# A change to a kernel

A Trainium2 kernel in raw Bass. Each change is traced through the code before it is run; then its result is given, and at the end why.

## The inputs

The reference program's inputs, by name, type and shape:

~~~text
x: float32 [2708, 256]
adj: float32 [2708, 2708]
L0_gnn_gat_W: float32 [3, 256, 256]
L0_gnn_gat_a: float32 [3, 512, 1]
L0_gnn_edge_Wih: float32 [768, 256]
L0_gnn_edge_Whh: float32 [768, 256]
L0_gnn_edge_bih: float32 [768]
L0_gnn_edge_bhh: float32 [768]
L0_gnn_node_Wih: float32 [768, 256]
L0_gnn_node_Whh: float32 [768, 256]
L0_gnn_node_bih: float32 [768]
L0_gnn_node_bhh: float32 [768]
L0_ffn_Wr: float32 [256, 8]
L0_ffn_br: float32 [8]
L0_ffn_W1: float32 [8, 256, 512]
L0_ffn_b1: float32 [8, 512]
L0_ffn_W2: float32 [8, 512, 256]
L0_ffn_b2: float32 [8, 256]
L0_ffn_gamma: float32 [256]
L0_ffn_beta: float32 [256]
~~~

## The kernel

This version passes the check below. Parts that the changes do not touch are left out, as marked.

~~~python
from contextlib import ExitStack
import concourse.bass as bass
from concourse import mybir
P = 128
N = 2708
D = 256
KD = D // P
NT = (N + P - 1) // P
NP = NT * P
HEADS = 3
NC2 = 2 * HEADS
ALPHA = 0.2
# ... lines 13 to 15 left out
F = 512
FT = F // P
TOP_K = 2
CAPACITY = float(-(-N * 5 // (4 * E)))
GB = 4
NG = (NT + GB - 1) // GB
GSIZE = [min(GB, NT - GB * g) for g in range(NG)]
CH = GB * P
NCH = NG
LAST = NCH - 1
# ... lines 26 to 35 left out
        self.eng, self.sem, self.n = eng, sem, 0
# ... lines 37 to 40 left out
def build(nc, x_in, adj_t, adj_n, diag_in, ident_in, notid_in, gat_wt_in, gat_w_in, gat_a_in,
          gru_w_in, gru_b_in, wr_in, br_in, w1_in, b1_in, w2_in, b2_in, gamma_in, beta_in, out):
    s_dram = nc.dram_tensor("supportT_scratch", (P, KD, NP), F32, kind="Internal").ap()
    es_dram = nc.dram_tensor("attentionT_scratch", (P, KD, NP), F32, kind="Internal").ap()
    h_dram = nc.dram_tensor("normedT_scratch", (P, KD, NP), F32, kind="Internal").ap()
    eminus_dram = nc.dram_tensor("eminus_scratch", (HEADS, NP), F32, kind="Internal").ap()
    with ExitStack() as keep:
        def sb(name, shape, dt, ctx=keep):
            return ctx.enter_context(nc.sbuf_tensor(name, shape, dt))
        ident = sb("ident", [P, P], F32)
        eps = sb("eps", [P, 1], F32)
# ... lines 52 to 57 stand in the diff
                ident=ident, eps=eps,
                notid=sb("notid", [P, P], F32, graph),
                h_mov=sb("h_mov", [P, NT, 2 * D], F32R, graph),
                logit=sb("logit", [P, HEADS, NP], F32, graph),
                a_ring=a_ring,
                neg=sb("neg", [P, NT], F32, graph),
                negtot=sb("negtot", [P, 1], U32, graph),
            )
            with ExitStack() as sums:
# ... lines 67 to 79 stand in the diff
    chain(dve.tensor_tensor(mean, st[:, :, 1], st[:, :, 4], ALU.add))
    chain(dve.tensor_scalar(mean, mean, 0.5, None, ALU.mult))
    chain(dve.tensor_tensor(tmp, st[:, :, 1], st[:, :, 4], ALU.subtract))
# ... lines 83 to 89 stand in the diff
    with ExitStack() as ctx:
        def sb(name, shape, dt):
            return ctx.enter_context(nc.sbuf_tensor(name, shape, dt))
        def sem(name):
            return ctx.enter_context(nc.semaphore(name))
        x = sb("n_x", [P, NT, D], F32)
        st = sb("n_st", [P, NT, 6], F32)
        mean = sb("n_mean", [P, NT], F32)
        var = sb("n_var", [P, NT], F32)
        tmp = sb("n_tmp", [P, NT], F32)
        rstd = sb("n_rstd", [P, NT], F32)
# ... lines 101 to 120 left out
        tr_done = sem("n_tr_done")
        hT_done = sem("n_hT_done")
# ... lines 123 to 129 stand in the diff
            for c in range(len(XC) - 1):
                sp.dma_start(x[:, XC[c]:XC[c + 1], :],
                             x_in[XC[c]:XC[c + 1]].rearrange("t p d -> p t d")).then_inc(x_here[c], 16)
            sp.wait_ge(x_here[-1], 16)
            sp.dma_start(sh["a_ring"][:, 0], adj_t[0]).then_inc(adj_t_here, 16)
            sp.wait_ge(adj_t_here, 16)
            sp.dma_start(sh["a_ring"][:, 1], adj_t[1]).then_inc(adj_t_here, 16)
        @block.gpsimd
        def _(pool):
            pool.memset(sh["ones"][:], 1.0).then_inc(consts_set, 1)
            pool.memset(sh["eps"][:], LN_EPS).then_inc(consts_set, 1)
            pool.memset(up[:], 0.0).then_inc(consts_set, 1)
            pool.memset(um[:], 1.0).then_inc(consts_set, 1)
            def store(p, u):
                pool.wait_ge(hT_done, p + 1)
                pool.dma_start(h_dram[:, :, bass.ds(p * 2 * P, 2 * P)], hT[:, u]).then_inc(hT_out[u], 16)
            with pool.Fori(0, PAIRS // 2) as i:
# ... lines 147 to 154 stand in the diff
            act.dma_start(sh["notid"][:], notid_in).then_inc(consts_here, 16)
            act.dma_start(gwt[:], gat_wt_in).then_inc(consts_here, 16)
            act.dma_start(ga[:], gat_a_in).then_inc(consts_here, 16)
            act.wait_ge(var_done, 1)
            act.wait_ge(consts_set, 4)
            act.activation(tmp[:], var[:], ACT.Sqrt, bias=eps_of(sh)).then_inc(std_done, 1)
            act.wait_ge(wa_ready, 1)
            act.copy(wa[:], psV[:]).then_inc(wa_copied, 1)
            def high(p, u):
                act.wait_ge(h_done, p + 1)
                act.copy(h_mov[:, bass.ds(2 * p, 2), 0:D], h[:, u]).then_inc(hi_done, 1)
            def hT_copy(p, u, i):
                act.wait_ge(tr_done, p + 1)
                if not isinstance(i, int) or i:
                    act.wait_ge(u_done, p - 1)
                    act.wait_ge(hT_out[u], 16 * i)
                act.copy(hT[:, u], psT[:, u].rearrange("p (t k n) -> p k t n", t=2, k=KD)).then_inc(hT_done, 1)
# ... lines 172 to 182 left out
        def _(dve):
            chain = Chain(dve, dve_step)
# ... lines 185 to 231 left out
        def _(pe):
# ... lines 233 to 262 left out
            with pe.Fori(1, PAIRS // 2) as i:
                turn(2 * i + 1, 1)
                turn(2 * i + 2, 0)
# ... lines 266 to 272 stand in the diff
        def sb(name, shape, dt):
            return ctx.enter_context(nc.sbuf_tensor(name, shape, dt))
        def sem(name):
            return ctx.enter_context(nc.semaphore(name))
# ... lines 277 to 280 left out
        half = sb("s_half", [P, D], F32)
# ... lines 282 to 286 left out
        eminus = sb("s_eminus", [HEADS, NP], F32)
# ... lines 288 to 298 left out
        sum_done = sem("s_sum_done")
        e_done = sem("s_e_done")
# ... lines 301 to 310 stand in the diff
            for u in range(2):
                sp.wait_ge(masks_done, NT - 1 + u)
                sp.wait_ge(lo_done, NT - 1 + u)
                if u:
                    sp.wait_ge(adj_here, 16)
                sp.dma_start(a_ring[:, u], adj_n[u]).then_inc(adj_here, 16)
        @block.gpsimd
        def _(pool):
# ... lines 319 to 325 stand in the diff
        def _(act):
            def split(t, u):
                act.wait_ge(diag_off, t + 1)
                if not isinstance(t, int) or t >= 2:
                    act.wait_ge(mains_done, t - 1)
                act.copy(hi[:, u], a_ring[:, u]).then_inc(hi_done, 1)
            def load(t, u):
                act.wait_ge(a_here, 16 * t)
                act.wait_ge(lo_done, t - 1)
                act.wait_ge(masks_done, t - 1)
                act.dma_start(a_ring[:, u], adj_t[t]).then_inc(a_here, 16)
            def halves(t, u):
# ... lines 338 to 340 left out
                act.copy(half[:], psS[:, u, D:2 * D]).then_inc(half_done, 1)
            def results(t):
                act.wait_ge(posts_done, t + 1)
                if not isinstance(t, int) or t:
                    act.wait_ge(sT_out, 16 * t)
                act.copy(sT[:], psT[:, 0:D].rearrange("p (k n) -> p k n", k=KD)).then_inc(sT_done, 1)
# ... lines 347 to 361 left out
            with act.Fori(1, NT // 2 - 2) as i:
# ... lines 363 to 366 left out
            turn(NT - 1, 1, False, False)
            halves(NT - 1, 1)
# ... lines 369 to 375 stand in the diff
                dve.wait_ge(a_here, 16 * (t + 1))
                d = a_ring[:, u, bass.ds(t * P, P)]
                dve.tensor_tensor(d, d, notid[:], ALU.mult).then_inc(diag_off, 1)
                dve.wait_ge(diag_off, t + 1)
                if not isinstance(t, int) or t >= 2:
                    dve.wait_ge(mains_done, t - 1)
                dve.tensor_scalar(pos[:, u], a_ring[:, u], 0.0, None, ALU.is_gt)
                dve.tensor_scalar(ngt[:, u], a_ring[:, u], 0.0, None, ALU.is_lt).then_inc(masks_done, 1)
                dve.wait_ge(hi_done, t + 1)
                dve.tensor_tensor(lo[:, u], a_ring[:, u], hi[:, u].bitcast(F32), ALU.subtract).then_inc(lo_done, 1)
            def post(t, u):
# ... lines 387 to 389 left out
                dve.tensor_reduce(e0[:], psE[:, u, 0:3 * NC2].rearrange("p (q c) -> p c q", q=3), AX.X,
                                  ALU.add).then_inc(sum_done, 1)
                dve.tensor_copy(neg[:, bass.ds(t, 1)], psE[:, u, 3 * NC2:3 * NC2 + 1])
                dve.wait_ge(sum_done, t + 1)
                dve.scalar_tensor_tensor(e1[:], e0[:], ALPHA, e0[:], ALU.mult, ALU.max).then_inc(e_done, 1)
                dve.wait_ge(half_done, t + 1)
                dve.tensor_tensor(s[:], psS[:, u, 0:D], half[:], ALU.add).then_inc(s_done, 1)
# ... lines 397 to 409 left out
            dve.tensor_reduce(negsum[:], neg[:], AX.X, ALU.add).then_inc(neg_here, 1)
# ... lines 411 to 413 left out
        def _(pe):
# ... lines 415 to 445 left out
            with pe.Fori(1, NT // 2 - 1) as i:
                main(2 * i + 1, 1, lambda: post(2 * i))
                main(2 * i + 2, 0, lambda: post(2 * i + 1))
            main(NT - 1, 1, lambda: post(NT - 2))
            post(NT - 1)
# ... lines 451 to 457 stand in the diff
    TR = 3
    SPI = 2 * HEADS
# ... lines 460 to 466 left out
    with ExitStack() as ctx:
        def sb(name, shape, dt):
            return ctx.enter_context(nc.sbuf_tensor(name, shape, dt))
        def sem(name):
            return ctx.enter_context(nc.semaphore(name))
        w_nat = sb("a_w", [P, SPI, NP], F32)
        mask = sb("a_mask", [P, NP], BF16)
# ... lines 474 to 476 left out
        gw = sb("a_gw", [P, HEADS, KD, 2 * D], F32R)
        gw_raw = w_nat[:, SPI - 1, 0:HEADS * KD * D].rearrange("p (h k d) -> p h k d", h=HEADS, k=KD)
# ... lines 479 to 496 left out
        gw_hi = sem("a_gw_hi")
        gw_lo = sem("a_gw_lo")
        diag_off = sem("a_diag_off")
        mask_done = sem("a_mask_done")
# ... lines 501 to 515 left out
        gT_lo_done = sem("a_gT_lo_done")
        proj_done = sem("a_proj_done")
        ehalf_done = sem("a_ehalf_done")
# ... lines 519 to 525 stand in the diff
            if not isinstance(v, int) or v > 0:
                eng.wait_ge(s, v)
        def later(i, k, by):
            return i + (k + by) // SPI, (k + by) % SPI
        def loop(eng, body):
            body(0, False)
            with eng.Fori(1, ITERS - 1) as i:
# ... lines 533 to 535 left out
        def _(sp):
            sp.wait_ge(w_pool, 2 * NT)
            sp.wait_ge(w_dve, NT)
            for g in range(2):
                sp.dma_start(landing(a_ring, g, 0, KD, 3 * D), gru_w_in[g]).then_inc(gru_w_here[g], 16)
        @block.gpsimd
        def _(pool):
            def weights(i, k):
                if k % HEADS == HEADS - 1:
                    return
                pool.wait_ge(exp_done, SPI * i + k + 1)
                w = w_nat[:, k]
                pool.tensor_tensor(w, w, a_ring[:, k // HEADS], ALU.mult).then_inc(w_pool, 1)
            def store(t):
                pool.wait_ge(esT_done, t + 1)
                pool.dma_start(es_dram[:, :, bass.ds(t * P, P)], esT[:]).then_inc(esT_out, 16)
            def body(i, last):
                for k in range(SPI):
                    if not (last and k + EE >= SPI):
                        weights(*later(i, k, EE))
                    if k % HEADS == HEADS - 1 and (k > HEADS or not isinstance(i, int) or i):
                        store(2 * i + k // HEADS - 1)
            pool.wait_ge(w_pool, 1)
# ... lines 559 to 572 stand in the diff
                    at_least(act, rare_here, 16 * s)
                    at_least(act, tr_done, NG * (s - SPI + 2))
                    act.dma_start(w_nat[:, (k + 1) % SPI],
                                  eminus_dram[k % HEADS:k % HEADS + 1, :].to_broadcast([P, NP])).then_inc(rare_here, 16)
            def exps(i, k, half):
                s = SPI * i + k
                if half == 0:
# ... lines 580 to 599 left out
            def gT_half(s):
                act.wait_ge(gt_done, s + 1)
                at_least(act, proj_done, s)
                act.copy(gT_hi[:], psG[:, 0:D]).then_inc(gT_hi_done, 1)
# ... lines 604 to 611 left out
            def load(t, u):
                act.wait_ge(a_here, 16 * t)
                act.wait_ge(w_pool, 2 * (t - 1))
                act.wait_ge(w_dve, t - 1)
                act.dma_start(a_ring[:, u], adj_n[t]).then_inc(a_here, 16)
# ... lines 617 to 652 left out
            es_half(NT - 1)
            esT_copy(NT - 1)
# ... lines 655 to 664 stand in the diff
                d = a_ring[:, u, bass.ds(t * P, P)]
                dve.tensor_tensor(d, d, notid[:], ALU.mult).then_inc(diag_off, 1)
            def masks(i, u):
# ... lines 668 to 670 left out
                dve.tensor_scalar(mask[:], a_ring[:, u], 0.0, NEG_INF, ALU.is_equal, ALU.mult).then_inc(mask_done, 1)
            def logits(i, k, half):
                s = SPI * i + k
                c = slice(half * HALF, (half + 1) * HALF)
                if half == 0:
# ... lines 676 to 681 stand in the diff
                if half:
                    ins.then_inc(logits_done, 1)
            def maximum(i, k):
                s = SPI * i + k
                with dve.If(has_negatives > 0):
                    dve.wait_ge(rare_here, 16 * (s + 1))
                    for half in range(2):
# ... lines 689 to 696 left out
                dve.tensor_scalar(nmx[:, k:k + 1], mx[:, k, 0:1], mx[:, k, 1:2], -1.0, ALU.max,
                                  ALU.mult).then_inc(nmx_done, 1)
            def weights(i, k, half):
                if half == 0:
                    dve.wait_ge(exp_done, SPI * i + k + 1)
                c = slice(half * HALF, (half + 1) * HALF)
                w = w_nat[:, k, c]
                ins = dve.tensor_tensor(w, w, a_ring[:, k // HEADS, c], ALU.mult)
                if half:
                    ins.then_inc(w_dve, 1)
            def lo_group(i, k, gi):
# ... lines 708 to 711 left out
                dve.tensor_tensor(wt_lo[:, slot, 0:n], psW[:, (k * NG + gi) % TR, 0:n],
                                  wt_hi[:, slot, 0:n].bitcast(F32), ALU.subtract).then_inc(lo_done, 1)
# ... lines 714 to 767 left out
            masks(0, 0)
            for k in range(LE):
# ... lines 770 to 775 stand in the diff
            diagonal(0, 1)
            masks(0, 1)
# ... lines 778 to 782 left out
        def _(pe):
# ... lines 784 to 807 left out
            def g_transposes(s):
                pe.wait_ge(g_done, s + 1)
                at_least(pe, gT_lo_done, s)
                for c in range(KD):
                    last = pe.transpose(psG[:, c * P:(c + 1) * P], g[:, c * P:(c + 1) * P], ident[:])
                last.then_inc(gt_done, 1)
# ... lines 814 to 819 stand in the diff
                    pe.matmul(psX[:], gT_hi[:, c * P:(c + 1) * P], gw[:, hd, c, :],
                              start=(hd == 0 and c == 0), stop=False)
                    last = pe.matmul(psX[:, 0:D], gT_lo[:, c * P:(c + 1) * P], gw[:, hd, c, 0:D],
# ... lines 823 to 830 left out
            def body(i, last):
                for k in range(SPI):
# ... lines 833 to 835 left out
                    for gi in range(NG):
# ... lines 837 to 841 left out
                            es_transposes(2 * i + k // HEADS - 1)
                        if gi == 2 and before:
# ... lines 844 to 850 stand in the diff
            g_transposes(STEPS - 1)
            project(STEPS - 1, SPI - 1)
# ... lines 853 to 859 stand in the diff
        def sb(name, shape, dt):
            return ctx.enter_context(nc.sbuf_tensor(name, shape, dt))
        def sem(name):
            return ctx.enter_context(nc.semaphore(name))
        x = sb("r_x", [P, NT, D], F32)
        diag = sb("r_diag", [P, NT], F32)
        w_raw = [landing(a_ring, g, 0, KD, 3 * D) for g in range(2)]
# ... lines 867 to 870 left out
        raw = sb("r_raw", [P, 2, 3, KD, CH], F32)
# ... lines 872 to 881 left out
        total = sb("r_total", [P, KD, CH], F32)
# ... lines 883 to 892 left out
        raw_here = sem("r_raw_here")
        att_here = sem("r_att_here")
# ... lines 895 to 911 left out
        def positive(eng, s, v):
            if not isinstance(v, int) or v > 0:
                eng.wait_ge(s, v)
        def chunks(eng, body):
            body(0, WIDTHS[0])
            with eng.Fori(1, LAST) as c:
                body(c, CH)
# ... lines 919 to 926 stand in the diff
            sp.wait_ge(w_here[3], 16)
            sp.dma_start(x[:], x_in.rearrange("t p d -> p t d")).then_inc(x_here, 16)
        @block.scalar
        def _(act):
            def load(c, w):
                positive(act, raw_here, 32 * c)
                positive(act, att_here, 16 * c)
                positive(act, mix_done, UNITS * (c - 1))
                for m, (src, here) in enumerate(((s_dram, raw_here), (h_dram, raw_here), (es_dram, att_here))):
                    act.dma_start(raw[:, c % 2, m, :, 0:w], src[:, :, bass.ds(c * CH, w)]).then_inc(here, 16)
            def split(c, w, sources=range(3)):
                positive(act, n_ready, UNITS * (c - 1))
                for m in sources:
                    if m == 0:
                        act.wait_ge(raw_here, 32 * (c + 1))
                    if m == 2:
                        act.wait_ge(att_here, 16 * (c + 1))
                    act.copy(v_hi[:, c % 2, m, :, 0:w], raw[:, c % 2, m, :, 0:w]).then_inc(v_hi_done, 1)
            def unit(c, u, w):
# ... lines 946 to 949 left out
                act.activation(r[:, u % 2, 0:w], psR[:, u % 2, 0:w], ACT.Sigmoid,
                               bias=brz[:, g, f:f + 1]).then_inc(r_done, 1)
                act.wait_ge(z_ready, k + 1)
                act.activation(z[:, u % 2, 0:w], psZ[:, u % 2, 0:w], ACT.Sigmoid,
                               bias=brz[:, g, KD + f:KD + f + 1]).then_inc(z_done, 1)
                act.wait_ge(t2_done, k + 1)
# ... lines 956 to 962 stand in the diff
            split_weights(0)
            split_weights(1)
            split(0, WIDTHS[0], (0, 1))
            act.wait_ge(brz_done, 1)
            def body(c, w):
                first = isinstance(c, int) and c == 0
# ... lines 969 to 1001 left out
        def _(dve):
# ... lines 1003 to 1052 left out
            def body(c, w, nxt):
                first = isinstance(c, int) and c == 0
# ... lines 1055 to 1072 left out
        def _(pe):
# ... lines 1074 to 1101 left out
            def body(c, w):
                first = isinstance(c, int) and c == 0
# ... lines 1104 to 1117 left out
def ffn_stage(nc, ident, eps, a_ring, x1, stats, wr_in, br_in, w1_in, b1_in, w2_in, b2_in,
              gamma_in, beta_in, out):
    WIDTHS = [CH] * (NCH - 1) + [GSIZE[LAST] * P]
    ROWS_LAST = N - (NT - 1) * P
# ... lines 1122 to 1125 left out
    with ExitStack() as ctx:
        def sb(name, shape, dt):
            return ctx.enter_context(nc.sbuf_tensor(name, shape, dt))
        def sem(name):
            return ctx.enter_context(nc.semaphore(name))
        mean = sb("f_mean", [P, NT], F32)
        var = sb("f_var", [P, NT], F32)
        tmp = sb("f_tmp", [P, NT], F32)
        rstd = sb("f_rstd", [P, NT], F32)
        xn = sb("f_xn", [P, NT, D], F32)
# ... lines 1136 to 1141 stand in the diff
        row = sb("f_row", [1, 16, E], F32)
        col = sb("f_col", [1, 16], F32)
        idx = sb("f_idx", [1, E], U32)
        wb = sb("f_wb", [P, TOP_K], F32)
        w1r = [landing(a_ring, k, 0, KD, F) for k in range(TOP_K)]
        w1_hi = sb("f_w1_hi", [P, TOP_K, KD, F], F32R)
# ... lines 1148 to 1150 left out
        b1 = sb("f_b1", [P, TOP_K, FT], F32)
        b2 = sb("f_b2", [P, TOP_K, D], F32)
        b2s = sb("f_b2s", [P, D], F32)
# ... lines 1154 to 1167 left out
        psT = ctx.enter_context(nc.psum_tensor("f_psT", [P, 3, 512], F32))
        psO = ctx.enter_context(nc.psum_tensor("f_psO", [P, GB, 512], F32))
        psM = ctx.enter_context(nc.psum_tensor("f_psM", [P, 512], F32))
        consts_here = sem("f_consts_here")
        dve_step = sem("f_dve_step")
        ones_set = sem("f_ones_set")
# ... lines 1174 to 1179 stand in the diff
        ex_need = sem("f_ex_need")
        ex_done = sem("f_ex_done")
# ... lines 1182 to 1185 left out
        xt_done = sem("f_xt_done")
        x_hi_done = sem("f_x_hi_done")
# ... lines 1188 to 1194 stand in the diff
        w2_hi_done = sem("f_w2_hi_done")
        w2_lo_done = sem("f_w2_lo_done")
# ... lines 1197 to 1214 left out
        def positive(eng, s, v):
            if not isinstance(v, int) or v > 0:
                eng.wait_ge(s, v)
        @block.sync
        def _(sp):
            for dst, src in ((wr, wr_in), (br, br_in), (gamma, gamma_in), (beta, beta_in)):
                sp.dma_start(dst[:], src).then_inc(consts_here, 16)
# ... lines 1222 to 1232 stand in the diff
            pool.wait_ge(consts_here, 64)
            pool.wait_ge(xn_done, NT)
            pool.tensor_tensor(x1[:], x1[:], beta[:].rearrange("p (o d) -> p o d", o=1).to_broadcast([P, NT, D]),
                               ALU.add).then_inc(x1b_done, 1)
            pool.wait_ge(x1b_done, 1)
            def finish(c, tiles):
                pool.wait_ge(o_done, GB * c + tiles)
                g = gamma[:].rearrange("p (o d) -> p o d", o=1).to_broadcast([P, tiles, D])
                pool.tensor_tensor(o[:, 0:tiles], o[:, 0:tiles], g, ALU.mult).then_inc(og_done, 1)
                pool.wait_ge(og_done, c + 1)
                pool.tensor_tensor(o[:, 0:tiles], o[:, 0:tiles], x1[:, bass.ds(GB * c, tiles)],
                                   ALU.add).then_inc(oo_done, 1)
                pool.wait_ge(oo_done, c + 1)
                pool.dma_start(out[bass.ds(GB * c, tiles)].rearrange("t p d -> p t d"),
                               o[:, 0:tiles]).then_inc(stored, 16)
            with pool.Fori(0, LAST) as c:
                finish(c, GB)
            finish(LAST, GSIZE[LAST])
            pool.wait_ge(stored, 16 * NCH)
        @block.scalar
# ... lines 1253 to 1258 stand in the diff
                act.wait_ge(ex_need, j + 1)
                act.activation(row[:, a, 0:n], row[:, a - 1, 0:n], ACT.Exp, bias=col[:, 2 * j:2 * j + 1],
                               accum_out=col[:, 2 * j + 1:2 * j + 2]).then_inc(ex_done, 1)
            act.wait_ge(wb_ready, 1)
            act.copy(wb[:], psM[:, 32:32 + TOP_K]).then_inc(wb_done, 1)
            for g in range(NG):
                for k in range(KD):
                    j = KD * g + k
# ... lines 1267 to 1278 stand in the diff
                act.copy(y_low[:, 0:w // P], psO[:, 0:w // P, D:2 * D]).then_inc(y_low_done, 1)
            def deviation(c, w):
                act.wait_ge(v3_done, c + 1)
                act.activation(std3[:, 0:w // P], var3[:, 0:w // P], ACT.Sqrt, bias=eps[:, 0:1]).then_inc(s3_done, 1)
            def chunk(c, w):
                for e in range(EF):
# ... lines 1285 to 1287 left out
                    act.activation(hid[:, e % 2, 0:w], psT[:, BANK[e], 0:w], ACT.Gelu,
                                   bias=b1[:, e // FT, e % FT:e % FT + 1]).then_inc(gelu_done, 1)
# ... lines 1290 to 1295 stand in the diff
                        deviation(c - 1, CH)
            chunk(0, WIDTHS[0])
            with act.Fori(1, LAST) as c:
                chunk(c, CH)
            chunk(LAST, WIDTHS[LAST])
            low_half(LAST, WIDTHS[LAST])
            deviation(LAST, WIDTHS[LAST])
        @block.vector
        def _(dve):
            chain = Chain(dve, dve_step)
            moments(dve, chain, stats, mean[:], var[:], tmp[:])
# ... lines 1307 to 1315 stand in the diff
            chain(dve.tensor_tensor(lg, psM[0:1, 16:16 + E], br[:], ALU.add))
            chain(dve.tensor_reduce(col[:, 0:1], lg, AX.X, ALU.max))
            dve.tensor_scalar(col[:, 0:1], col[:, 0:1], -1.0, None, ALU.mult).then_inc(ex_need, 1)
            dve.wait_ge(ex_done, 1)
            chain(dve.reciprocal(col[:, 6:7], col[:, 1:2]))
            chain(dve.tensor_scalar(rw, e1, col[:, 6:7], None, ALU.mult))
# ... lines 1322 to 1326 left out
            dve.tensor_scalar(col[:, 2:3], col[:, 2:3], -1.0, None, ALU.mult).then_inc(ex_need, 1)
# ... lines 1328 to 1332 left out
            dve.tensor_scalar(col[:, 4:5], row[:, 8, 0:1], -1.0, None, ALU.mult).then_inc(ex_need, 1)
            dve.wait_ge(ex_done, 3)
            chain(dve.reciprocal(col[:, 8:9], col[:, 5:6]))
            dve.tensor_scalar(row[:, 10, 0:TOP_K], row[:, 9, 0:TOP_K], col[:, 8:9], None, ALU.mult).then_inc(top_done, 1)
            for g in range(NG):
                for k in range(KD):
                    j = KD * g + k
                    n = GSIZE[g] * P
                    dve.wait_ge(x_hi_done, j + 1)
# ... lines 1342 to 1348 stand in the diff
                dve.tensor_scalar(w2r[k], w2r[k], wb[:, k:k + 1], None, ALU.mult).then_inc(w2_scaled, 1)
# ... lines 1350 to 1365 stand in the diff
                dve.wait_ge(y_low_done, c + 1)
                dve.tensor_tensor(y[:, 0:tiles], psO[:, 0:tiles, 0:D], y_low[:, 0:tiles],
                                  ALU.add).then_inc(y_high_done, 1)
            def add_bias(c, tiles):
                dve.wait_ge(y_high_done, c + 1)
                dve.wait_ge(xb_done, GB * c + tiles)
                dve.tensor_tensor(y[:, 0:tiles], y[:, 0:tiles], xn[:, bass.ds(GB * c, tiles)],
                                  ALU.add).then_inc(y_done, 1)
            def statistics(c, tiles):
# ... lines 1375 to 1382 left out
                dve.tensor_tensor(v_, s_[:, :, 2], s_[:, :, 5], ALU.add).then_inc(v3_step, 1)
                dve.wait_ge(v3_step, 4 * c + 2)
                dve.tensor_scalar(m_, m_, 0.5, None, ALU.mult)
                dve.scalar_tensor_tensor(p_, p_, 0.25, p_, ALU.mult, ALU.mult).then_inc(v3_step, 1)
                dve.wait_ge(v3_step, 4 * c + 3)
                dve.scalar_tensor_tensor(v_, v_, 1.0 / D, p_, ALU.mult, ALU.add).then_inc(v3_done, 1)
            def normalise(c, tiles):
                dve.wait_ge(s3_done, c + 1)
                dve.reciprocal(rstd3[:, 0:tiles], std3[:, 0:tiles]).then_inc(v3_step, 1)
                dve.wait_ge(v3_step, 4 * c + 4)
                positive(dve, stored, 16 * c)
                for q in range(tiles):
                    dve.tensor_scalar(o[:, q], y[:, q], mean3[:, q:q + 1], rstd3[:, q:q + 1],
                                      ALU.subtract, ALU.mult).then_inc(o_done, 1)
            def chunk(c, w):
# ... lines 1398 to 1403 stand in the diff
                        if e == 1:
                            add_bias(c - 1, GB)
                        if e == 2:
# ... lines 1407 to 1413 stand in the diff
            chunk(LAST, WIDTHS[LAST])
            tiles = GSIZE[LAST]
            high_half(LAST, tiles)
            add_bias(LAST, tiles)
            statistics(LAST, tiles)
            normalise(LAST, tiles)
# ... lines 1420 to 1431 stand in the diff
            for k in range(KD):
                last = pe.matmul(psM[0:1, 16:16 + E], mT[:, k:k + 1], wr[:, k], start=(k == 0), stop=(k == KD - 1))
# ... lines 1434 to 1445 left out
            pe.matmul(psM[:, 32:32 + TOP_K], ones[0:1, :], row[:, 10, 0:TOP_K], start=True, stop=True).then_inc(wb_ready, 1)
# ... lines 1447 to 1473 left out
            def chunk(c, w, nxt):
                first = isinstance(c, int) and c == 0
# ... lines 1476 to 1494 left out
def kernel(x, adj, L0_gnn_gat_W, L0_gnn_gat_a, L0_gnn_edge_Wih, L0_gnn_edge_Whh, L0_gnn_edge_bih, L0_gnn_edge_bhh,
# ... lines 1496 to 1500 left out
    def rows(a):
# ... lines 1502 to 1511 left out
    gw = np.asarray(L0_gnn_gat_W)
# ... lines 1513 to 1546 left out
~~~

## The check

Each version is built for the chip and then run in the instruction-level simulator with its race detector on. The run must end, and the outputs must be finite and agree with the reference within bounds. A version can fail by a data race, a semaphore race, a deadlock, NaN or inf, wrong values, a read of memory that it has not written, or a refusal by the build. The simulator fills memory that was never written with NaN and refuses most reads of bytes that still belong to an earlier tile. The race detector takes semaphore waits and drains, with what follows from them, as order. Queue order serves between TensorE's matmuls and transposes, except in the row-tile case below; on another engine it does not order a compute instruction's write after an earlier compute instruction's read, whatever the distance. It also counts as data races, when nothing orders them, two engines on one PSUM bank and 32-partition quadrant, reads included; two matmuls from different row tiles of one tiling mode into one bank and quadrant; and two Pool instructions in which different Q7 cores both read or both write the same 16 partitions, the cores being counted from each operand's start partition. A wait on an engine's compute instruction covers its earlier compute instructions. Most reads of SBUF or PSUM bytes last written under another tensor's name are refused, padding included.

## Change 1, to the kernel above

~~~diff
--- before.py
+++ after.py
@@ -52,6 +52,10 @@
         a_ring = sb("a_ring", [P, 2, NP], F32)
         adj_t_here = keep.enter_context(nc.semaphore("adj_t_here"))
         adj_here = keep.enter_context(nc.semaphore("adj_here"))
+        h_out = [keep.enter_context(nc.semaphore(f"h_out{u}")) for u in range(2)]
+        s_out = keep.enter_context(nc.semaphore("s_out"))
+        es_out = keep.enter_context(nc.semaphore("es_out"))
+        eminus_out = keep.enter_context(nc.semaphore("eminus_out"))
         gru_w_here = [keep.enter_context(nc.semaphore(f"gru_w_here{g}")) for g in range(4)]
         with ExitStack() as graph:
             shared = dict(
@@ -67,13 +71,15 @@
                 shared["up"] = sb("up", [P, NT, 20], BF16, sums)
                 shared["ones"] = sb("ones", [P, P], F32, sums)
                 shared["um"] = sb("um", [P, NT, 20], BF16, sums)
-                norm_stage(nc, shared, x_in, ident_in, notid_in, gat_wt_in, gat_a_in, h_dram, adj_t,
-                           adj_t_here)
-                support_stage(nc, shared, adj_t, adj_t_here, s_dram, eminus_dram, adj_n, adj_here)
-            attention_stage(nc, shared, adj_n, adj_here, gat_w_in, es_dram, eminus_dram, gru_w_in, gru_w_here)
+                norm_stage(nc, shared, x_in, ident_in, notid_in, gat_wt_in, gat_a_in, h_dram, h_out,
+                           adj_t, adj_t_here)
+                support_stage(nc, shared, adj_t, adj_t_here, s_dram, s_out, eminus_dram, eminus_out, adj_n, adj_here)
+            attention_stage(nc, shared, adj_n, adj_here, gat_w_in, es_dram, es_out, eminus_dram, eminus_out,
+                            gru_w_in, gru_w_here)
         x1 = sb("x1", [P, NT, D], F32)
         stats = sb("stats", [P, NT, 6], F32)
-        gru_stage(nc, ident, a_ring, x1, stats, x_in, diag_in, gru_w_in, gru_w_here, gru_b_in, s_dram, es_dram, h_dram)
+        gru_stage(nc, ident, a_ring, x1, stats, x_in, diag_in, gru_w_in, gru_w_here, gru_b_in, s_dram, es_dram, h_dram,
+                  h_out, s_out, es_out)
         ffn_stage(nc, ident, eps, a_ring, x1, stats, wr_in, br_in, w1_in, b1_in, w2_in, b2_in,
                   gamma_in, beta_in, out)
 def moments(dve, chain, st, mean, var, tmp):
@@ -83,7 +89,7 @@
     chain(dve.scalar_tensor_tensor(tmp, tmp, 0.25, tmp, ALU.mult, ALU.mult))
     chain(dve.tensor_tensor(var, st[:, :, 2], st[:, :, 5], ALU.add))
     chain(dve.scalar_tensor_tensor(var, var, 1.0 / D, tmp, ALU.mult, ALU.add))
-def norm_stage(nc, sh, x_in, ident_in, notid_in, gat_wt_in, gat_a_in, h_dram, adj_t, adj_t_here):
+def norm_stage(nc, sh, x_in, ident_in, notid_in, gat_wt_in, gat_a_in, h_dram, hT_out, adj_t, adj_t_here):
     ident, h_mov, up, um = sh["ident"], sh["h_mov"], sh["up"], sh["um"]
     XC = [0, 6, 12, 18, NT]
     PAIRS = NT // 2
@@ -123,7 +129,6 @@
         u_done = sem("n_u_done")
         wa_ready = sem("n_wa_ready")
         wa_copied = sem("n_wa_copied")
-        hT_out = [sem(f"n_hT_out{u}") for u in range(2)]
         block = ctx.enter_context(nc.Block())
         @block.sync
         def _(sp):
@@ -147,8 +152,6 @@
                 store(2 * i, 0)
                 store(2 * i + 1, 1)
             store(PAIRS - 1, 0)
-            pool.wait_ge(hT_out[0], 16 * (PAIRS // 2 + 1))
-            pool.wait_ge(hT_out[1], 16 * (PAIRS // 2))
         @block.scalar
         def _(act):
             act.dma_start(ident[:], ident_in).then_inc(consts_here, 16)
@@ -266,7 +269,7 @@
             project(PAIRS - 1, 0)
 def eps_of(sh):
     return sh["eps"][:, 0:1]
-def support_stage(nc, sh, adj_t, a_here, s_dram, eminus_dram, adj_n, adj_here):
+def support_stage(nc, sh, adj_t, a_here, s_dram, sT_out, eminus_dram, eminus_out, adj_n, adj_here):
     ident, ones, notid, h_mov, logit = sh["ident"], sh["ones"], sh["notid"], sh["h_mov"], sh["logit"]
     a_ring, up, um, neg = sh["a_ring"], sh["up"], sh["um"], sh["neg"]
     with ExitStack() as ctx:
@@ -301,10 +304,8 @@
         posts_done = sem("s_posts_done")
         sT_done = sem("s_sT_done")
         bcast_done = sem("s_bcast_done")
-        sT_out = sem("s_sT_out")
         neg_here = sem("s_neg_here")
         neg_all = sem("s_neg_all")
-        eminus_out = sem("s_eminus_out")
         block = ctx.enter_context(nc.Block())
         @block.sync
         def _(sp):
@@ -319,7 +320,6 @@
             def store(t):
                 pool.wait_ge(sT_done, t + 1)
                 pool.dma_start(s_dram[:, :, bass.ds(t * P, P)], sT[:]).then_inc(sT_out, 16)
-                pool.wait_ge(sT_out, 16 * (t + 1))
             with pool.Fori(0, NT) as t:
                 store(t)
         @block.scalar
@@ -369,7 +369,6 @@
             results(NT - 1)
             act.wait_ge(bcast_done, NT)
             act.dma_start(eminus_dram, eminus[:]).then_inc(eminus_out, 16)
-            act.wait_ge(eminus_out, 16)
         @block.vector
         def _(dve):
             def prepare(t, u):
@@ -451,7 +450,8 @@
             pe.wait_ge(neg_here, 1)
             pe.wait_ge(bcast_done, NT)
             pe.matmul(psT[:, 256:257], ones[:], negsum[:], start=True, stop=True).then_inc(neg_all, 1)
-def attention_stage(nc, sh, adj_n, a_here, gat_w_in, es_dram, eminus_dram, gru_w_in, gru_w_here):
+def attention_stage(nc, sh, adj_n, a_here, gat_w_in, es_dram, esT_out, eminus_dram, eminus_out,
+                    gru_w_in, gru_w_here):
     ident, notid, h_mov, logit, a_ring = sh["ident"], sh["notid"], sh["h_mov"], sh["logit"], sh["a_ring"]
     LT = 3
     WR = 4
@@ -519,7 +519,6 @@
         es_done = sem("a_es_done")
         est_done = sem("a_est_done")
         esT_done = sem("a_esT_done")
-        esT_out = sem("a_esT_out")
         rare_here = sem("a_rare_here")
         block = ctx.enter_context(nc.Block())
         def at_least(eng, s, v):
@@ -559,14 +558,13 @@
             weights(0, 1)
             loop(pool, body)
             store(NT - 1)
-            pool.wait_ge(esT_out, 16 * NT)
         @block.scalar
         def _(act):
             act.dma_start(gw_raw, gat_w_in).then_inc(gw_here, 16)
             has_negatives = act.value_load(sh["negtot"][0:1, 0:1])
+            act.wait_ge(eminus_out, 16)
             act.wait_ge(gw_here, 16)
             act.copy(gw[:, :, :, 0:D], gw_raw).then_inc(gw_hi, 1)
-            act.wait_ge(gw_lo, 1)
             def rare(i, k):
                 s = SPI * i + k
                 with act.If(has_negatives > 0):
@@ -655,10 +653,6 @@
         @block.vector
         def _(dve):
             has_negatives = dve.value_load(sh["negtot"][0:1, 0:1])
-            dve.wait_ge(gw_hi, 1)
-            dve.tensor_tensor(gw[:, :, :, D:2 * D], gw_raw, gw[:, :, :, 0:D].bitcast(F32),
-                              ALU.subtract).then_inc(gw_lo, 1)
-            dve.wait_ge(gw_lo, 1)
             def diagonal(i, u):
                 t = 2 * i + u
                 dve.wait_ge(a_here, 16 * (t + 1))
@@ -676,6 +670,8 @@
                     dve.wait_ge(mask_done, 2 * i + k // HEADS + 1)
                     at_least(dve, tr_done, NG * (s - SPI + 1))
                     at_least(dve, exp_done, s - SPI + 1)
+                    if isinstance(s, int) and s == SPI - 1:
+                        dve.wait_ge(gw_lo, 1)
                     dve.memset(carrier[:, k:k + 1], 0.0)
                 ins = dve.tensor_tensor_reduce(w_nat[:, k, c], mask[:, c], logit[:, k % HEADS, c], 1.0, -3.0e38,
                                                ALU.add, ALU.max, mx[:, k, half:half + 1])
@@ -770,6 +766,10 @@
                 logits(0, k, 0)
                 logits(0, k, 1)
                 maximum(0, k)
+                if k == 0:
+                    dve.wait_ge(gw_hi, 1)
+                    dve.tensor_tensor(gw[:, :, :, D:2 * D], gw_raw, gw[:, :, :, 0:D].bitcast(F32),
+                                      ALU.subtract).then_inc(gw_lo, 1)
                 if k == 1:
                     dve.wait_ge(exp_done, 1)
                     dve.tensor_tensor(w_nat[:, 0], w_nat[:, 0], a_ring[:, 0], ALU.mult).then_inc(w_pool, 1)
@@ -814,6 +814,8 @@
             def project(s, k, i=None):
                 hd = k % HEADS
                 pe.wait_ge(gT_lo_done, s + 1)
+                if isinstance(s, int) and s == 0:
+                    pe.wait_ge(gw_lo, 1)
                 if hd == 0:
                     at_least(pe, es_done, 2 * i + k // HEADS)
                 for c in range(KD):
@@ -844,7 +846,6 @@
                             g_transposes(s - 1)
                         if gi == 4 and before:
                             project(s - 1, (k - 1) % SPI, i)
-            pe.wait_ge(gw_lo, 1)
             for gi in range(LT):
                 transposes(0, 0, gi)
             loop(pe, body)
@@ -853,7 +854,8 @@
             es_transposes(NT - 1)
 def landing(a_ring, u, start, k, m):
     return a_ring[:, u, start:start + k * m].rearrange("p (k m) -> p k m", k=k)
-def gru_stage(nc, ident, a_ring, x1, stats, x_in, diag_in, gru_w_in, w_here, gru_b_in, s_dram, es_dram, h_dram):
+def gru_stage(nc, ident, a_ring, x1, stats, x_in, diag_in, gru_w_in, w_here, gru_b_in, s_dram, es_dram, h_dram,
+              h_out, s_out, es_out):
     WIDTHS = [CH] * (NCH - 1) + [GSIZE[LAST] * P]
     UNITS = 4
     with ExitStack() as ctx:
@@ -919,8 +921,15 @@
             body(LAST, WIDTHS[LAST])
         @block.sync
         def _(sp):
+            sp.wait_ge(s_out, 16 * NT)
+            sp.wait_ge(h_out[0], 16 * (NT // 2 + 1) // 2)
+            sp.wait_ge(h_out[1], 16 * (NT // 2 - 1) // 2)
+            sp.dma_start(raw[:, 0, 0], s_dram[:, :, 0:CH]).then_inc(raw_here, 16)
+            sp.dma_start(raw[:, 0, 1], h_dram[:, :, 0:CH]).then_inc(raw_here, 16)
             sp.dma_start(b[:], gru_b_in).then_inc(consts_here, 16)
             sp.dma_start(diag[:], diag_in).then_inc(consts_here, 16)
+            sp.wait_ge(es_out, 16 * NT)
+            sp.dma_start(raw[:, 0, 2], es_dram[:, :, 0:CH]).then_inc(att_here, 16)
             for g in range(2, 4):
                 sp.wait_ge(w_lo_done, g - 1)
                 sp.dma_start(w_raw[g % 2], gru_w_in[g]).then_inc(w_here[g], 16)
@@ -956,7 +965,6 @@
                 positive(act, mix_done, k)
                 act.activation(n[:, 0:w], t2[:, 0:w], ACT.Tanh,
                                bias=b[:, 2 * g, 2 * KD + f:2 * KD + f + 1]).then_inc(n_done, 1)
-            load(0, WIDTHS[0])
             def split_weights(g):
                 act.wait_ge(w_here[g], 16)
                 act.copy(w_hi[:, g], w_raw[g % 2]).then_inc(w_hi_done, 1)
@@ -1136,6 +1144,7 @@
         xT_hi = sb("f_xT_hi", [P, KD, NP], F32R)
         xT_lo = sb("f_xT_lo", [P, KD, NP], F32R)
         ones = sb("f_ones", [P, P], F32)
+        total = sb("f_total", [1, D], F32)
         mT = sb("f_mT", [P, KD], F32)
         wr = sb("f_wr", [P, KD, E], F32)
         br = sb("f_br", [1, E], F32)
@@ -1174,6 +1183,8 @@
         var_done = sem("f_var_done")
         std_done = sem("f_std_done")
         xn_done = sem("f_xn_done")
+        sum_ready = sem("f_sum_ready")
+        sum_done = sem("f_sum_done")
         mean_ready = sem("f_mean_ready")
         mT_done = sem("f_mT_done")
         logits_ready = sem("f_logits_ready")
@@ -1188,7 +1199,8 @@
         x_lo_done = sem("f_x_lo_done")
         w1_here = [sem(f"f_w1_here{k}") for k in range(TOP_K)]
         w2_here = [sem(f"f_w2_here{k}") for k in range(TOP_K)]
-        b_here = sem("f_b_here")
+        b1_here = sem("f_b1_here")
+        b2_here = sem("f_b2_here")
         w1_hi_done = sem("f_w1_hi_done")
         w1_lo_done = sem("f_w1_lo_done")
         w2_scaled = sem("f_w2_scaled")
@@ -1222,11 +1234,11 @@
             sp.wait_ge(idx_done, 1)
             chosen = [sp.value_load(idx[0:1, k:k + 1], min_val=0, max_val=E - 1) for k in range(TOP_K)]
             for k, e in enumerate(chosen):
-                sp.dma_start(b1[:, k], b1_in[e]).then_inc(b_here, 16)
+                sp.dma_start(b1[:, k], b1_in[e]).then_inc(b1_here, 16)
                 sp.dma_start(w1r[k], w1_in[e]).then_inc(w1_here[k], 16)
                 sp.dma_start(w2r[k], w2_in[e]).then_inc(w2_here[k], 16)
             for k, e in enumerate(chosen):
-                sp.dma_start(b2[:, k], b2_in[e]).then_inc(b_here, 16)
+                sp.dma_start(b2[:, k], b2_in[e]).then_inc(b2_here, 16)
         @block.gpsimd
         def _(pool):
             pool.memset(ones[:], 1.0).then_inc(ones_set, 1)
@@ -1253,6 +1265,8 @@
         def _(act):
             act.wait_ge(var_done, 1)
             act.activation(tmp[:], var[:], ACT.Sqrt, bias=eps[:, 0:1]).then_inc(std_done, 1)
+            act.wait_ge(sum_ready, 1)
+            act.copy(total[:], psM[0:1, D:2 * D]).then_inc(sum_done, 1)
             act.wait_ge(mean_ready, 1)
             act.mul(mT[:], psM[:, 0:KD], 1.0 / N).then_inc(mT_done, 1)
             for j, (a, n) in enumerate(((1, E), (5, E), (9, TOP_K))):
@@ -1267,12 +1281,13 @@
                     n = GSIZE[g] * P
                     act.wait_ge(xt_done, j + 1)
                     act.copy(xT_hi[:, k, g * CH:g * CH + n], psT[:, j % 3, 0:n]).then_inc(x_hi_done, 1)
-            for k in range(TOP_K):
+            def weights(k):
                 act.wait_ge(w1_here[k], 16)
                 act.copy(w1_hi[:, k], w1r[k]).then_inc(w1_hi_done, 1)
                 act.wait_ge(w2_scaled, k + 1)
                 act.copy(w2[:, k * FT:(k + 1) * FT, 0:D], w2r[k]).then_inc(w2_hi_done, 1)
-            act.wait_ge(b_here, 32 * TOP_K)
+            weights(0)
+            act.wait_ge(b1_here, 16 * TOP_K)
             def low_half(c, w):
                 act.wait_ge(out_ready, EF * (c + 1))
                 positive(act, y_high_done, c)
@@ -1290,6 +1305,8 @@
                     act.wait_ge(gelu_done, j + 1)
                     positive(act, out_ready, EF * (c - 1) + e + 1)
                     act.copy(hid_hi[:, e, 0:w], hid[:, e % 2, 0:w]).then_inc(h_hi_done, 1)
+                    if e == 1 and isinstance(c, int) and c == 0:
+                        weights(1)
                     if e == 0 and not (isinstance(c, int) and c == 0):
                         low_half(c - 1, CH)
                     if e == 4 and not (isinstance(c, int) and c == 0):
@@ -1307,9 +1324,11 @@
             dve.nop().then_inc(var_done, 1)
             dve.wait_ge(std_done, 1)
             chain(dve.reciprocal(rstd[:], tmp[:]))
-            with dve.Fori(0, NT) as t:
-                dve.tensor_scalar(xn[:, t], x1[:, t], mean[:, bass.ds(t, 1)], rstd[:, bass.ds(t, 1)],
-                                  ALU.subtract, ALU.mult).then_inc(xn_done, 1)
+            with dve.Fori(0, 2) as half:
+                for q in range(NT // 2):
+                    t = half * (NT // 2) + q
+                    dve.tensor_scalar(xn[:, t], x1[:, t], mean[:, bass.ds(t, 1)], rstd[:, bass.ds(t, 1)],
+                                      ALU.subtract, ALU.mult).then_inc(xn_done, 1)
             dve.wait_ge(consts_here, 64)
             dve.wait_ge(logits_ready, 1)
             lg, e1, rw, sc, e2 = (row[:, a] for a in (0, 1, 2, 3, 5))
@@ -1342,7 +1361,7 @@
                     dve.tensor_tensor(xT_lo[:, k, g * CH:g * CH + n], psT[:, j % 3, 0:n],
                                       xT_hi[:, k, g * CH:g * CH + n].bitcast(F32), ALU.subtract).then_inc(x_lo_done, 1)
             dve.wait_ge(wb_done, 1)
-            for k in range(TOP_K):
+            def weights(k):
                 dve.wait_ge(w1_hi_done, k + 1)
                 dve.tensor_tensor(w1_lo[:, k], w1r[k], w1_hi[:, k].bitcast(F32), ALU.subtract).then_inc(w1_lo_done, 1)
                 dve.wait_ge(w2_here[k], 16)
@@ -1350,16 +1369,18 @@
                 dve.wait_ge(w2_hi_done, k + 1)
                 dve.tensor_tensor(w2[:, k * FT:(k + 1) * FT, D:2 * D], w2r[k],
                                   w2[:, k * FT:(k + 1) * FT, 0:D].bitcast(F32), ALU.subtract).then_inc(w2_lo_done, 1)
-            dve.wait_ge(b_here, 32 * TOP_K)
-            chain(dve.tensor_scalar(b2s[:], b2[:, 0], wb[:, 0:1], None, ALU.mult))
-            chain(dve.scalar_tensor_tensor(b2s[:], b2[:, 1], wb[:, 1:2], b2s[:], ALU.mult, ALU.add))
+            weights(0)
+            def mixed_bias():
+                dve.wait_ge(b2_here, 16 * TOP_K)
+                chain(dve.tensor_scalar(b2s[:], b2[:, 0], wb[:, 0:1], None, ALU.mult))
+                chain(dve.scalar_tensor_tensor(b2s[:], b2[:, 1], wb[:, 1:2], b2s[:], ALU.mult, ALU.add))
             def low_part(c, e, w):
                 j = EF * c + e
                 dve.wait_ge(h_hi_done, j + 1)
                 dve.tensor_tensor(hid_lo[:, e, 0:w], hid[:, e % 2, 0:w], hid_hi[:, e, 0:w].bitcast(F32),
                                   ALU.subtract).then_inc(h_lo_done, 1)
             def bias(c, e, tiles):
-                if e < tiles:
+                if 0 <= e < tiles:
                     t = GB * c + e
                     dve.tensor_tensor(xn[:, t], xn[:, t], b2s[:], ALU.add).then_inc(xb_done, 1)
             def high_half(c, tiles):
@@ -1398,6 +1419,10 @@
                 first = isinstance(c, int) and c == 0
                 for e in range(EF):
                     low_part(c, e, w)
+                    if first and e == 1:
+                        weights(1)
+                    if first and e == FT - 1:
+                        mixed_bias()
                     if not first:
                         if e == 0:
                             high_half(c - 1, GB)
@@ -1407,7 +1432,7 @@
                             statistics(c - 1, GB)
                         if e == 5:
                             normalise(c - 1, GB)
-                    bias(c, e, w // P)
+                    bias(c, e - FT, w // P)
             chunk(0, WIDTHS[0])
             with dve.Fori(1, LAST) as c:
                 chunk(c, CH)
@@ -1420,12 +1445,15 @@
         @block.tensor
         def _(pe):
             pe.wait_ge(ones_set, 1)
+            for t in range(NT):
+                pe.wait_ge(xn_done, t + 1)
+                rows = P if t < NT - 1 else ROWS_LAST
+                last = pe.matmul(psM[0:1, D:2 * D], ones[0:rows, 0:1], xn[0:rows, t, :],
+                                 start=(t == 0), stop=(t == NT - 1))
+            last.then_inc(sum_ready, 1)
+            pe.wait_ge(sum_done, 1)
             for k in range(KD):
-                for t in range(NT):
-                    pe.wait_ge(xn_done, t + 1)
-                    rows = P if t < NT - 1 else ROWS_LAST
-                    last = pe.matmul(psM[:, k:k + 1], xn[0:rows, t, k * P:(k + 1) * P], ones[0:rows, 0:1],
-                                     start=(t == 0), stop=(t == NT - 1))
+                last = pe.matmul(psM[:, k:k + 1], total[:, k * P:(k + 1) * P], ones[0:1, 0:1], start=True, stop=True)
             last.then_inc(mean_ready, 1)
             pe.wait_ge(mT_done, 1)
             pe.wait_ge(consts_here, 64)
~~~

### Trace

1. Hunks in order.
   - Build: `h_out`, `s_out`, `es_out` and `eminus_out` move to `keep`.
   - Norm: Pool's two closing waits on `hT_out` go.
   - Support: `pool.wait_ge(sT_out, 16 * (t + 1))` and `act.wait_ge(eminus_out, 16)` go.
   - Attention: Pool's closing `esT_out` wait goes, Activation gains the `eminus_out` wait, and `gw_lo` moves behind step 0 with its waits spread out.
   - GRU: SP loads chunk 0 of `raw` after waits on the stores, and `load(0, ...)` goes.
   - FFN: `total`, `sum_ready` and `sum_done` appear, `b_here` splits, `weights` becomes a function, `mixed_bias` and `bias` move later, the `xn` loop is half unrolled, and the mean goes through `psM[0:1, D:2*D]`.

2. Counts of the moved semaphores. NT = 22 and PAIRS = 11. Norm stores with u=0 are p = 0,2,4,6,8,10, six of them, total 96. With u=1 there are five, total 80. The GRU waits are `16 * (NT // 2 + 1) // 2` = 16*12//2 = 96 and 16*10//2 = 80. `s_out` and `es_out` end at 352 = 16*22. The counts agree, and the DRAM reads in the GRU are ordered behind all the stores.

3. GRU loads. SP adds 16 twice to `raw_here` and 16 to `att_here`. `split(0)` waits for 32 and 16. `load(1)` waits for 32 and 16 before issuing, so Activation's later DRAM reads also follow SP's store waits. Chunk 0 is 512 wide and fills `raw[:, 0, m]`. `w_here[2]` is loaded behind the `es_out` wait, and that store needs nothing from the GRU, so there is no cycle.

4. `gw_lo`. The read of `gw_raw` sits in `w_nat[:, 5]`. DVE issues the subtraction at k=0 after `wait_ge(gw_hi, 1)`. Activation sets `gw_hi` from its DMA, without needing DVE first. Who overwrites slot 5? `logits` at s=5 waits for `gw_lo`. PE's `project` waits at s=0, an integer in the peeled body, before any read of `gw`. The rare load into slot 5 at s=4 has `NG * (s - SPI + 2)` = 0 and so no `tr_done` wait. What precedes it on Activation is partly in left-out lines, and it runs only with negatives present. That point stays open but is secondary.

5. FFN mean. 22 matmuls of [rows,1] by [rows,256] accumulate in partition 0, columns 256 to 511 of the one bank of `psM`. Activation copies after `sum_ready`, and PE waits `sum_done` before writing columns 0 and 1, so the two engines never meet in the bank. `total[:, k*P:...]` is [1,128] and `ones[0:1, 0:1]` is [1,1], which gives [128,1]. The last tile has 20 rows, and `ones` is set by Pool behind `ones_set`. Legal and written before read.

6. FFN `xn` loop. `half * 11 + q` gives 0..10 then 11..21, and `xn_done` reaches 22 in order. Fine.

7. FFN weights. Activation's chunk 0 does e=0, then e=1, then `weights(1)`, which needs `w2_scaled` = 2. DVE does `low_part` for e=0 and 1, then `weights(1)`, waiting for `w1_hi_done` = 2. These two interlock without a cycle. PE's waits on `w1_lo_done` stand in left-out lines. If they demanded both experts before e=0 there would be a cycle, but nothing printed shows that.

8. FFN bias. `bias(c, e - FT)` runs for e=4..7, after `mixed_bias` at e=3 has waited for b2 = 32. Chunk 5 has two tiles, at e=4 and 5, and `xb_done` ends at 22, which `add_bias(LAST)` asks for. This closes.

9. The removed waits also guarded SBUF. Norm's `hT` is local to that stage: no parameter or `shared` entry carries it. Its last stores, p=9 on u=1 and p=10 on u=0, read `hT` by DMA. Activation's `wait_ge(hT_out[u], 16 * i)` covers only earlier reuse of a half. After these, `hT_out` is next waited for in `gru_stage`. Does anything in `support_stage` wait for it? Pool waits `sT_done`, Activation waits `diag_off` and `mains_done`, DVE waits `a_here`, and none names `h_out`. The Trainium skill's DMA page says the completion semaphore is the ordering an author has, since issuing a DMA is not its completion.

10. Are the bytes reused? When norm's `ExitStack` closes its tensors are freed, and support allocates at the same base. Norm's `x` takes 22*256*4 = 22528 bytes, and `hT` lies in the region after it. Support holds the two-slot buffers `pos`, `ngt`, `hi` and `lo`, each NP wide per slot. If `hi` is four bytes per element it alone is 22528 bytes. Their declarations are left out, but such buffers span well past the place of `hT`. DVE writes `pos[:, 0]` and `ngt[:, 0]` with only `a_here` and `diag_off` behind it, then `lo`, and Activation writes `hi`. These writes overlap a DMA read that no printed wait orders.

11. Does the end of the `Block` help? The engines may meet there, but the Trainium skill's PSUM page says that a drain waits for the engine to go idle. It does not say that a transfer already handed to the DMA engines is complete. The removed waits stood exactly at that point. What the block's end does about Pool's transfers is not printed, and this is the main doubt.

12. The same question for support's exit. The store of t=21 reads `sT` unwaited, since Activation's `wait_ge(sT_out, 16 * t)` reaches only 336. The `eminus` store, issued by Activation, reads `eminus[:]`, also local to support. Attention's base lies lower by about the freed `up`, `ones` and `um`, 880+512+880 = 2272 bytes. `w_nat` takes 67584 bytes and `mask` 5632 more. DVE writes `mask` and `w_nat` waiting only on `a_here`, `mask_done` and its own counts. The new `act.wait_ge(eminus_out, 16)` orders Activation's later work and, through `gw_hi`, DVE's work from the `gw_lo` subtraction on. It does not order DVE's first `masks(0, 0)` and `logits(0, 0)`, nor the `gw_raw` DMA issued before it. `sT` has no such wait at all.

13. Attention's exit. The last `esT` store is likewise unwaited by Pool. In the GRU only SP waits `es_out` early. Activation's `split_weights(0)` can write a new tensor over that space without it. Whether the addresses meet is hidden.

14. Weighing. The FFN and GRU data paths close on the printed lines. The semaphores were lengthened to outlive their stages, but the source tiles `hT`, `sT`, `eminus` and `esT` were not. The first fault met should be support's writes of its masks or splits over `hT` while the last norm stores still read it. That is reported as an unordered read and write of one SBUF range. A block end that covers outstanding transfers, or a lucky layout, would be needed to escape. The expectation is a data race.

Verdict before the run: it fails with a data race (chance of passing: 30 in 100).

### Result

The version failed with a data race.

~~~text
RaceCondition: Single-core race (core 0)
WRITE(a_mask) without proper synchronization with prior op READ(s_eminus) that updates eminus_out to 16, but this WRITE only waited on eminus_out >= 0. The prior op is SDMA packets on HWDGE queue of Activation (qActDynamicHW) engines 0,1,2 (#24 on engine 0).
Prior Instruction I-678 : ACT DMACopy wait:S[s_bcast_done]>=22 out=[dt.float32@eminus_scratch_set:[[2816, 3], [1, 2816]]] in=[dt.float32@s_eminus_set:[[2816, 3], [1, 2816]]] queue=qActDynamicHW mode=Copy oob_is_err=True cce_op=AluOpType.bypass single_packet=False ant_dge_precooked=True  update:S[eminus_out]+=16
Current Instruction I-2459 : DVE TensorScalarPtr wait:S[a_diag_off]>=1 out=[dt.bfloat16@a_mask_set:[[2816, 128], [1, 2816]]] in=[dt.float32@a_ring_set:[[5632, 128], [1, 2816]], 0, -9000000000000000] op0=AluOpType.is_equal reverse0=False op1=AluOpType.mult reverse1=False apply_transpose=False is_tensor_scalar_addr=False is_scalar_tensor_tensor=False is_tensor_tensor_scan=False negate_second_output=False  update:S[a_mask_done]++1
~~~

## Trying a fix

Step 12 found it. The READ is `act.dma_start(eminus_dram, eminus[:])`, sending `eminus_out` to 16; the WRITE is DVE's `mask[:]` in `masks(0, 0)`, which counted 0. The waits on the last stores of `sT`, `esT` and `hT` are gone too. Waits on the reads before each stage's tensors are freed cure it for every later writer.

~~~diff
--- before.py
+++ after.py
@@ -153,4 +153,6 @@
                 store(2 * i + 1, 1)
             store(PAIRS - 1, 0)
+            pool.wait_ge(hT_out[0], 16 * (PAIRS // 2 + 1))
+            pool.wait_ge(hT_out[1], 16 * (PAIRS // 2))
         @block.scalar
         def _(act):
@@ -323,4 +325,5 @@
             with pool.Fori(0, NT) as t:
                 store(t)
+            pool.wait_ge(sT_out, 16 * NT)
         @block.scalar
         def _(act):
@@ -370,4 +373,5 @@
             act.wait_ge(bcast_done, NT)
             act.dma_start(eminus_dram, eminus[:]).then_inc(eminus_out, 16)
+            act.wait_ge(eminus_out, 16)
         @block.vector
         def _(dve):
@@ -559,4 +563,5 @@
             loop(pool, body)
             store(NT - 1)
+            pool.wait_ge(esT_out, 16 * NT)
         @block.scalar
         def _(act):
~~~

Each stage now ends only after the DMA reads of its local tensors: 16 for `eminus`, 352 for `sT` and `esT`, 96 and 80 for `hT`. No wait needs a later stage, so no cycle arises, and no space is added. The early GRU loads, the later `gw_lo` and the FFN changes stay. The first race hid those parts; the main risk is a fault there, such as PE's left-out waits on the second expert's weights. Chance of passing: 70 in 100.

The patched version passed the check.

The run confirms that the patched version passes, in the simulator and not on a chip. The `eminus` wait cures the reported race. The patch adds more order than is shown to be needed: the waits on the last stores of `sT`, `esT` and `hT` were missing too, but whether the block's end already ordered these Pool stores is not shown, their overlap is a guess at left-out addresses, and no run tested those waits alone. It gives up the overlap of the `eminus` store with the next stage. Attention's `act.wait_ge(eminus_out, 16)` could now go.

## Why change 1 failed

The rule is the message's, and the Trainium skill's DMA page agrees: the full completion increment shows that a transfer is done, and a compute write to a tile's bytes needs that transfer known complete first. Before the change Activation's own wait at the end of `support_stage` held that stage open until the read of `eminus` was over, and every engine of the next stage came after it. A chip is exposed too: the store could write mask bytes into `eminus_dram`. The printed code reads that only under `has_negatives > 0`; no chip run is shown.

The trace in hindsight. The forecast was right. Step 12 decided it: it names the `eminus` store, DVE's `masks(0, 0)`, and why the moved wait misses it.

Step 14 is false where it says "the first fault met should be support's writes of its masks or splits over `hT`": the reported pair is `a_mask` and `s_eminus`. That choice rested on step 10, whose "These writes overlap a DMA read that no printed wait orders" states as fact a guess at left-out declarations and addresses. No run shows an `hT` overlap.

Step 11's doubt is settled for this Activation store: the block's end did not order it. The unwaited last stores of `hT`, `sT` and `esT`, named in steps 9, 12 and 13, are not confirmed by the message; the patched version waits for all of them, so its pass does not tell which waits were needed. Step 4's open point on the rare load raised no report in the patched version, which prints no `gw_lo` wait before `rare`. Step 7 feared a cycle through PE's waits; the patched version ran to its end with those lines unchanged, so there is none.

To carry over. When a completion wait moves from the end of a stage to a later one, check not only the reader of the destination but every engine that may overwrite the freed source tile before the wait reaches it.
